# Semaphore lifetime across the phases of a decoder-layer kernel, and the order of the final loads and stores in the expert phase

A Trainium2 kernel in raw Bass, reviewed for correctness before it was run.

## The reference

~~~python
import numpy as np
import jax
import jax.numpy as jnp
def _softmax(x, axis=-1):
    return jax.nn.softmax(x, axis=axis)
def _gelu(x):
    return jax.nn.gelu(x, approximate=True)
def _silu(x):
    return jax.nn.silu(x)
def _sigmoid(x):
    return jax.nn.sigmoid(x)
def _layernorm(x, axis=-1, eps=1e-05):
    m = jnp.mean(x, axis=axis, keepdims=True)
    v = jnp.var(x, axis=axis, keepdims=True)
    return (x - m) / jnp.sqrt(v + eps)
def _scatter_add(tgt, idx, src, axis=0):
    return tgt.at[idx].add(src)
def _segment_sum(src, seg, n):
    return jax.ops.segment_sum(src, seg, n)
kernel_name = 'mk_decoder_preln_d1_seqx_r2_27368e'
def setup_inputs(seed: int=0):
    np.random.seed(seed)
    _w = jnp.asarray
    def _rec_inputs():
        import jax
        import jax.numpy as jnp
        _rk = jax.random.key(seed)
        x = -0.0002928 + 1 * jax.random.normal(jax.random.fold_in(_rk, 1), (4, 1024, 512), jnp.float32)
        _lenS = 1024 - jax.random.randint(jax.random.fold_in(_rk, 7), (4,), 0, max(1, 1024 // 4) + 1, jnp.int32)
        _lenS2 = 1601 - jax.random.randint(jax.random.fold_in(_rk, 8), (4,), 0, max(1, 1601 // 4) + 1, jnp.int32)
        _ctx_1024P = jax.random.normal(jax.random.fold_in(_rk, 11), (4, 16, 512), jnp.float32)
        _ctx_1024c = jax.random.dirichlet(jax.random.fold_in(_rk, 511), 0.3 * jnp.ones((16,), jnp.float32), (4, 1601))
        _ctx_1024t = jnp.einsum('bsk,bkd->bsd', _ctx_1024c, _ctx_1024P)
        _ctx_1024t = _ctx_1024t * jax.lax.rsqrt(jnp.mean(jnp.square(_ctx_1024t)) + 1e-12) * 0.953939
        ctx_1024 = -1.39393e-06 + 0.999914 * (_ctx_1024t + 0.3 * jax.random.normal(jax.random.fold_in(_rk, 611), (4, 1601, 512), jnp.float32))
        _validS = jnp.arange(1024)[None, :] < _lenS[:, None]
        _validS2 = jnp.arange(1601)[None, :] < _lenS2[:, None]
        _causal = jnp.tril(jnp.ones((1024, 1024), dtype=bool))
        mask_1x1xSxS2_ik0 = jnp.where(jnp.broadcast_to(_validS2[0:1, None, None, :], (1, 1, 1024, 1601)), 0, 1).astype(jnp.int32)
        return (x, ctx_1024, mask_1x1xSxS2_ik0)
    x, ctx_1024, mask_1x1xSxS2_ik0 = _rec_inputs()
    def _L0_attn_setup():
        import jax, jax.numpy as jnp
        import numpy as np
        B, S, D, DV = (1, 2048, 512, 512)
        key = jax.random.key(seed)
        kq, kk, kv, ks, kp = jax.random.split(key, 5)
        return {'q': jax.random.normal(kq, (B, S, D), dtype=jnp.float32), 'k': jax.random.normal(kk, (B, S, D), dtype=jnp.float32), 'v': jax.random.normal(kv, (B, S, DV), dtype=jnp.float32), 'scale_factor': jax.random.normal(ks, (1,), dtype=jnp.float32), 'dropout_p': jax.random.uniform(kp, (1,), dtype=jnp.float32)}
    _L0_attn_all = _L0_attn_setup()
    _L0_attn_in = {k: v for k, v in _L0_attn_all.items() if k in ('k', 'v', 'scale_factor', 'dropout_p')}
    del _L0_attn_all
    def _L0_xattn_setup():
        import jax, jax.numpy as jnp
        import numpy as np
        D = 512
        H = 16
        DK = D // H
        B = 1
        S = 2048
        def _split_heads(x):
            b, s, _ = x.shape
            return x.reshape(b, s, H, DK).transpose(0, 2, 1, 3)
        key = jax.random.key(seed)
        ks = jax.random.split(key, 12)
        scale = 1.0 / np.sqrt(D)
        inp = {'Q': jax.random.normal(ks[0], (B, S, D), jnp.float32), 'K': jax.random.normal(ks[1], (B, S, D), jnp.float32), 'V': jax.random.normal(ks[2], (B, S, D), jnp.float32), 'Wq_w': jax.random.normal(ks[3], (D, D), jnp.float32) * scale, 'Wq_b': jax.random.normal(ks[4], (D,), jnp.float32) * scale, 'Wk_w': jax.random.normal(ks[5], (D, D), jnp.float32) * scale, 'Wk_b': jax.random.normal(ks[6], (D,), jnp.float32) * scale, 'Wv_w': jax.random.normal(ks[7], (D, D), jnp.float32) * scale, 'Wv_b': jax.random.normal(ks[8], (D,), jnp.float32) * scale, 'Wo_w': jax.random.normal(ks[9], (D, D), jnp.float32) * scale, 'Wo_b': jax.random.normal(ks[10], (D,), jnp.float32) * scale, 'mask': jnp.tril(jnp.ones((S, S), jnp.int32))[None, None, :, :]}
        return inp
    _L0_xattn_all = _L0_xattn_setup()
    _L0_xattn_in = {k: v for k, v in _L0_xattn_all.items() if k in ('Wq_w', 'Wq_b', 'Wk_w', 'Wk_b', 'Wv_w', 'Wv_b', 'Wo_w', 'Wo_b')}
    del _L0_xattn_all
    def _L0_ffn_setup():
        import jax, jax.numpy as jnp
        import numpy as np
        B, T, C, H, E, K = (4, 512, 512, 512, 8, 2)
        def _swiglu(x):
            a, b = jnp.split(x, 2, axis=-1)
            return jax.nn.silu(a) * b
        key = jax.random.key(seed)
        ks = jax.random.split(key, 6)
        s = 0.02
        x = jax.random.normal(ks[0], (B, T, C), jnp.float32)
        w_shared_in = jax.random.normal(ks[1], (C, 2 * H), jnp.float32) * s
        w_shared_out = jax.random.normal(ks[2], (H, C), jnp.float32) * s
        w1_shared = jax.random.normal(ks[3], (C, 2 * H), jnp.float32) * s
        w2 = jax.random.normal(ks[4], (E, H, C), jnp.float32) * s
        w_gate = jax.random.normal(ks[5], (C, E), jnp.float32) * s
        gate_bias = jnp.zeros((E,), jnp.float32)
        return {'x': x, 'w_shared_in': w_shared_in, 'w_shared_out': w_shared_out, 'w1_shared': w1_shared, 'w2': w2, 'w_gate': w_gate, 'gate_bias': gate_bias}
    _L0_ffn_all = _L0_ffn_setup()
    _L0_ffn_in = {k: v for k, v in _L0_ffn_all.items() if k in ('w_shared_in', 'w_shared_out', 'w1_shared', 'w2', 'w_gate', 'gate_bias')}
    del _L0_ffn_all
    return {'x': x, 'ctx_1024': ctx_1024, 'mask_1x1xSxS2_ik0': mask_1x1xSxS2_ik0, 'L0_attn_k': _L0_attn_in['k'], 'L0_attn_v': _L0_attn_in['v'], 'L0_attn_scale_factor': _L0_attn_in['scale_factor'], 'L0_attn_dropout_p': _L0_attn_in['dropout_p'], 'L0_xattn_Wq_w': _L0_xattn_in['Wq_w'], 'L0_xattn_Wq_b': _L0_xattn_in['Wq_b'], 'L0_xattn_Wk_w': _L0_xattn_in['Wk_w'], 'L0_xattn_Wk_b': _L0_xattn_in['Wk_b'], 'L0_xattn_Wv_w': _L0_xattn_in['Wv_w'], 'L0_xattn_Wv_b': _L0_xattn_in['Wv_b'], 'L0_xattn_Wo_w': _L0_xattn_in['Wo_w'], 'L0_xattn_Wo_b': _L0_xattn_in['Wo_b'], 'L0_ffn_w_shared_in': _L0_ffn_in['w_shared_in'], 'L0_ffn_w_shared_out': _L0_ffn_in['w_shared_out'], 'L0_ffn_w1_shared': _L0_ffn_in['w1_shared'], 'L0_ffn_w2': _L0_ffn_in['w2'], 'L0_ffn_w_gate': _L0_ffn_in['w_gate'], 'L0_ffn_gate_bias': _L0_ffn_in['gate_bias']}
def reference(x, ctx_1024, mask_1x1xSxS2_ik0, L0_attn_k, L0_attn_v, L0_attn_scale_factor, L0_attn_dropout_p, L0_xattn_Wq_w, L0_xattn_Wq_b, L0_xattn_Wk_w, L0_xattn_Wk_b, L0_xattn_Wv_w, L0_xattn_Wv_b, L0_xattn_Wo_w, L0_xattn_Wo_b, L0_ffn_w_shared_in, L0_ffn_w_shared_out, L0_ffn_w1_shared, L0_ffn_w2, L0_ffn_w_gate, L0_ffn_gate_bias):
    import jax
    import jax.numpy as jnp
    def _L0_attn_ref(q, k, v, scale_factor, dropout_p):
        import jax, jax.numpy as jnp
        import numpy as np
        B, S, D, DV = (1, 2048, 512, 512)
        b, s, d = q.shape
        step = s // 4
        scale = q[:, ::step].reshape(b, -1)
        qk = jnp.einsum('bsd,btd->bst', q, k)
        scaled_qk = qk * scale[:, None, :]
        softmax_qk = jax.nn.softmax(scaled_qk, axis=-1)
        return jnp.einsum('bst,btv->bsv', softmax_qk, v)
    def _L0_xattn_ref(Q, K, V, Wq_w, Wq_b, Wk_w, Wk_b, Wv_w, Wv_b, Wo_w, Wo_b, mask):
        import jax, jax.numpy as jnp
        import numpy as np
        D = 512
        H = 16
        DK = D // H
        B = 1
        S = 2048
        def _split_heads(x):
            b, s, _ = x.shape
            return x.reshape(b, s, H, DK).transpose(0, 2, 1, 3)
        q = _split_heads(Q @ Wq_w.T + Wq_b)
        k = _split_heads(K @ Wk_w.T + Wk_b)
        v = _split_heads(V @ Wv_w.T + Wv_b)
        scores = jnp.einsum('bhqd,bhkd->bhqk', q, k) / np.sqrt(DK).astype(np.float32)
        scores = jnp.where(mask == 0, jnp.float32(-1000000000.0), scores)
        attn = jax.nn.softmax(scores, axis=-1)
        out = jnp.einsum('bhqk,bhkd->bhqd', attn, v)
        out = out.transpose(0, 2, 1, 3).reshape(Q.shape[0], Q.shape[1], D)
        return out @ Wo_w.T + Wo_b
    def _L0_ffn_ref(x, w_shared_in, w_shared_out, w1_shared, w2, w_gate, gate_bias):
        import jax, jax.numpy as jnp
        import numpy as np
        B, T, C, H, E, K = (4, 512, 512, 512, 8, 2)
        def _swiglu(x):
            a, b = jnp.split(x, 2, axis=-1)
            return jax.nn.silu(a) * b
        Bx, Tx, Cx = x.shape
        S = Bx * Tx
        fx = x.reshape(S, Cx)
        shared_out = _swiglu(fx @ w_shared_in) @ w_shared_out
        logits = fx @ w_gate + gate_bias
        probs = jax.nn.softmax(logits, axis=-1)
        top_val, top_idx = jax.lax.top_k(probs, K)
        wdense = jnp.zeros((S, E), probs.dtype).at[jnp.arange(S)[:, None], top_idx].add(top_val)
        hid = _swiglu(fx @ w1_shared)
        routed_out = jnp.zeros_like(shared_out)
        for e in range(E):
            routed_out = routed_out + wdense[:, e:e + 1] * (hid @ w2[e])
        return (shared_out + routed_out).reshape(Bx, Tx, Cx)
    x = x + _L0_attn_ref(_layernorm(x, axis=-1), L0_attn_k, L0_attn_v, L0_attn_scale_factor, L0_attn_dropout_p)
    x = x + _L0_xattn_ref(_layernorm(x, axis=-1), ctx_1024, ctx_1024, L0_xattn_Wq_w, L0_xattn_Wq_b, L0_xattn_Wk_w, L0_xattn_Wk_b, L0_xattn_Wv_w, L0_xattn_Wv_b, L0_xattn_Wo_w, L0_xattn_Wo_b, mask_1x1xSxS2_ik0)
    x = x + _L0_ffn_ref(_layernorm(x, axis=-1), L0_ffn_w_shared_in, L0_ffn_w_shared_out, L0_ffn_w1_shared, L0_ffn_w2, L0_ffn_w_gate, L0_ffn_gate_bias)
    return x
_drawn_inputs = setup_inputs
def setup_inputs(seed=0):
    import zlib
    import numpy as np
    out = dict(_drawn_inputs(seed))
    spreads = {'L0_ffn_gate_bias': (0.0, 0.8)}
    factors = {'L0_xattn_Wq_b': 8.0,
     'L0_xattn_Wk_b': 64.0,
     'L0_ffn_w1_shared': 5.968,
     'L0_ffn_w2': 6.032,
     'L0_ffn_w_gate': 6.998,
     'L0_ffn_w_shared_in': 8.0,
     'L0_ffn_w_shared_out': 8.0}
    for name, (base, spread) in spreads.items():
        noise = np.random.default_rng([zlib.crc32(name.encode()), seed]).standard_normal(out[name].shape)
        drawn = base * np.exp(spread * noise) if base else spread * noise
        out[name] = jnp.asarray(drawn.astype(out[name].dtype))
    for name, factor in factors.items():
        out[name] = (out[name] * factor).astype(out[name].dtype)
    return out
~~~

## The kernel before

This version failed with a semaphore race:

~~~text
SemaphoreRace: SP (I-76) increments semaphore 106:sas_k_loaded0 from 0 to 16 but is not ordered after Pool (I-72), which cleared it: on hardware the increment may land before that and be discarded.
~~~

Parts that the change does not touch are left out, as marked.

~~~python
import concourse.bass as bass
from concourse import mybir
from concourse.alu_op_type import AluOpType as ALU
from contextlib import ExitStack
import itertools
import numpy as np
F32 = mybir.dt.float32
F32R = mybir.dt.float32r
BF16 = mybir.dt.bfloat16
I32 = mybir.dt.int32
U32 = mybir.dt.uint32
ACT = mybir.ActivationFunctionType
AX = mybir.AxisListType
ds = bass.ds
P = 128
B, S, D = 4, 1024, 512
TOK = B * S
DC = D // P
T1 = 2048
T1C = T1 // P
S2 = 1601
H, DK = 16, 32
E = 8
BANK = 512
EPS = 1e-5
LOWEST = -3.0e38
def words(ap):
    return ap.bitcast(F32)
def matmul3(pe, out, left, right, start, stop):
    (lh, ll), (rh, rl) = left, right
    pe.matmul(out, lh, rh, start=start, stop=False)
    pe.matmul(out, lh, rl, start=False, stop=False)
    return pe.matmul(out, ll, rh, start=False, stop=stop)
def allocator(ctx, nc, tag):
    def sb(name, shape, dt=F32):
        return ctx.enter_context(nc.sbuf_tensor(f"{tag}_{name}", shape, dt))
    def ps(name, shape, dt=F32):
        return ctx.enter_context(nc.psum_tensor(f"{tag}_{name}", shape, dt))
    mine = []
    def sem(name):
        mine.append(nc.alloc_semaphore(f"{tag}_{name}"))
        return mine[-1]
    ctx.callback(lambda: nc.clear_and_free_semaphores(mine) if mine else None)
    return sb, ps, sem
def make_identity(nc, ident, ident_b):
    with ExitStack() as ctx:
        _, _, sem = allocator(ctx, nc, "id")
        made = sem("made")
        with nc.Block() as block:
            @block.gpsimd
            def _(pool):
                pool.memset(ident[:, :], 0.0).then_inc(made, 1)
                pool.wait_ge(made, 1)
                pool.affine_select(out=ident[:, :], in_=ident[:, :], compare_op=ALU.not_equal,
                                   fill=1.0, base=0, pattern=[[-1, P]], channel_multiplier=1).then_inc(made, 1)
                pool.wait_ge(made, 2)
                pool.tensor_copy(ident_b[:, :], ident[:, :]).then_inc(made, 1)
def tokens(ap):
    return ap.rearrange("(t p) n -> t p n", p=P)
def one(ap, i):
    return ap[ds(i, 1)].squeeze(0)
def self_attention(nc, ident, x, k, v, x1):
    NB = T1 // BANK
    KB = BANK // P
    tiles = TOK // P
    with ExitStack() as keep:
        sb, _, _ = allocator(keep, nc, "sa")
        kT = [sb(f"kT_{part}", [P, DC, T1], F32R) for part in ("high", "low")]
        vs = [sb(f"v_{part}", [P, T1C, D], F32R) for part in ("high", "low")]
        scale = sb("scale", [P, B, NB, D])
        self_attention_setup(nc, ident, x, k, v, kT, vs, scale)
        self_attention_loop(nc, ident, x, x1, kT, vs, scale, NB, KB, tiles)
def self_attention_setup(nc, ident, x, k, v, kT, vs, scale):
    G, TILES, V_TILES, BANKS = B * 4, 4, 4, 8
    K_PARTS, V_PARTS = T1C // TILES, T1C // V_TILES
    rows_of_scale = x.rearrange("b (j r) n -> (b j) r n", j=4)[:, 0, :]
    k_rows = k[0].rearrange("(n r p) d -> n p r d", p=P, r=TILES)
    v_rows = v[0].rearrange("(n r p) d -> n p r d", p=P, r=V_TILES)
    with ExitStack() as ctx:
        sb, ps, sem = allocator(ctx, nc, "sas")
        k_in, banks = [sb(f"k_in{i}", [P, TILES, D]) for i in range(2)], ps("banks", [P, BANKS, DC, P])
        v_in = [sb(f"v_in{i}", [P, V_TILES, D]) for i in range(2)]
        stats = sb("stats", [P, G, 6])
        mean_var = sb("mean_var", [P, G, 2])
        var, rstd, power = sb("var", [P, G]), sb("rstd", [P, G]), sb("power", [P, G])
        k_loaded = [sem(f"k_loaded{i}") for i in range(2)]
        turned, k_high, k_low = sem("turned"), sem("k_high"), sem("k_low")
        v_loaded = [sem(f"v_loaded{i}") for i in range(2)]
        v_low = [sem("v_low_dve"), sem("v_low_pool")]
        v_high, s_loaded = sem("v_high"), sem("s_loaded")
        chain, pow_set, root = sem("chain"), sem("pow_set"), sem("root")
        groups = scale[:, :, :, :].rearrange("p b j d -> p (b j) d")
        def k_tile(part, n, r):
            first = (TILES * n + r) * P
            return kT[part][:, :, first:first + P]
        def v_tiles(part, n):
            return vs[part][:, n * V_TILES:(n + 1) * V_TILES, :]
        def low_v(eng, n):
            eng.wait_ge(v_high, n + 1)
            eng.tensor_tensor(v_tiles(1, n), v_in[n % 2][:, :, :], words(v_tiles(0, n)), ALU.subtract).then_inc(v_low[n % 2], 1)
        with nc.Block() as block:
# ... lines 102 to 152 left out
            def _(dve):
# ... lines 154 to 172 left out
                for g in range(G):
                    dve.tensor_scalar(groups[:, g, :], groups[:, g, :], mean_var[:, g, 0:1],
                                      rstd[:, g:g + 1], ALU.subtract, ALU.mult).then_inc(chain, 1)
                    if g == G // 2:
                        low_v(dve, 2)
def self_attention_loop(nc, ident, x, x1, kT, vs, scale, NB, KB, tiles):
    x_t, x1_t = tokens(x.rearrange("b s n -> (b s) n")), tokens(x1)
    with ExitStack() as ctx:
        sb, ps, sem = allocator(ctx, nc, "sal")
        x_norm, x_add = sb("x_norm", [P, D]), sb("x_add", [P, D])
        normed = sb("normed", [P, D])
# ... lines 184 to 211 left out
        with nc.Block() as block:
            @block.sync
            def _(sp):
# ... lines 215 to 225 left out
                load_norm(1)
                with sp.Fori(0, tiles - 2) as t:
                    load_norm(t + 2)
                    load_add(t)
                    store(t)
                for t in (tiles - 2, tiles - 1):
                    load_add(t)
                    store(t)
                sp.wait_ge(stored, 16 * (tiles + 2))
            @block.gpsimd
            def _(pool):
                pool.sem_inc(root, 2)
                pool.memset(power[:, :], -0.5).then_inc(constant, 1)
                pool.wait_ge(constant, 1)
                with pool.Fori(0, tiles) as t:
                    pool.wait_ge(stat, t + 1)
                    pool.tensor_tensor(rstd[:, :], var[:, :], power[:, :], ALU.pow).then_inc(root, 1)
            @block.tensor
            def _(pe):
# ... lines 245 to 294 left out
                turn(1)
                with pe.Fori(0, tiles - 2) as t:
                    tile(t, 2)
                tile(tiles - 2, 1)
                tile(tiles - 1, 0)
            @block.scalar
            def _(act):
# ... lines 302 to 326 left out
                exp(0)
                with act.Fori(0, tiles - 2) as t:
                    tile(t, 2)
                tile(tiles - 2, 1)
                tile(tiles - 1, 0)
            @block.vector
            def _(dve):
# ... lines 334 to 400 left out
                low_n(1)
                with dve.Fori(0, tiles - 2) as t:
                    tile(t, 2)
                tile(tiles - 2, 1)
                tile(tiles - 1, 0)
BLOCKS = 4
FULL = 3
TILES = [FULL] * (BLOCKS - 1) + [FULL + 1]
TILES_B = sum(TILES)
KEYS = [FULL * P] * (BLOCKS - 1) + [S2 - (BLOCKS - 1) * FULL * P]
MASKED = -1e9
QT = S // P
KT = (S2 + P - 1) // P
LAST = S2 - (KT - 1) * P
assert TILES_B == KT
class MaskPreparation:
    ROUNDS = [(0, 8), (8, KT)]
# ... lines 418 to 431 left out
    def vector(self, dve, t):
        dve.wait_ge(self.raw_in, 16 * (t + 1))
        dve.tensor_scalar(self.zero[:, :], self.raw[:, :], 0.0, None, ALU.is_equal).then_inc(self.zeroed, 1)
        dve.wait_ge(self.zeroed, t + 3)
        dve.tensor_reduce(self.none[:, :], self.zero[:, :], AX.X, ALU.min)
# ... lines 437 to 443 left out
        dve.wait_ge(self.kept, t + 2)
        dve.tensor_scalar(self.tile[:, :], self.zero[:, :], self.weight[:, 0:1], None, ALU.mult).then_inc(self.weighted, 1)
    def transposes(self, pe, t, part):
        pe.wait_ge(self.weighted, t + 1)
# ... lines 448 to 455 left out
    def copies(self, act, t, part):
# ... lines 457 to 460 left out
        if part == 0:
            act.activation(self.any_key[:, here], self.some_ps[:, 0:P], ACT.Copy)
            act.activation(self.mask_q[:, ds(t, 1), :].squeeze(1), self.tile[:, :], ACT.Copy).then_inc(self.kept, 1)
        else:
            act.activation(self.mask_t[0:LAST, KT - 1, here], self.turned_ps[0:LAST, KT - 1 - first, :], ACT.Copy)
        act.drain()
        act.activation(self.mask_t[:, first:whole, here], self.turned_ps[:, 0:whole - first, :], ACT.Copy).then_inc(self.copied, 1)
def split_weights(nc, ident, tag, weights, outs):
    with ExitStack() as ctx:
        sb, ps, sem = allocator(ctx, nc, tag)
        rows = sb("rows", [P, len(weights), DC, D])
        banks = ps("banks", [P, len(weights) * DC, DC, P])
# ... lines 473 to 497 left out
def context_keys_values(nc, ident, ident_b, context, Wk, bk, Wv, bv, mask, masks, kT_out, v_out):
    steps = B * BLOCKS
    with ExitStack() as keep:
# ... lines 501 to 504 left out
        with ExitStack() as ctx:
            sb, ps, sem = allocator(ctx, nc, "cxl")
            k_bias, v_bias = sb("k_bias", [P, DC]), sb("v_bias", [P, D])
            rows = sb("rows", [P, 2, 4, D])
            WIDE = max(KEYS) + 1
# ... lines 510 to 523 left out
            def even(q):
                return KEYS[q] + KEYS[q] % 2
            def size(q, r):
                return P if r < FULL else LAST
            def span(q):
                return slice(q * FULL * P, q * FULL * P + KEYS[q])
            def before(b, q):
                return TILES_B * b + (FULL * q if q >= 0 else -TILES[q])
            def row_parts(dram, b, q, tile):
                first = q * FULL * P
# ... lines 534 to 541 left out
            def loops(eng, body):
                def batch(b, last):
                    for q in range(BLOCKS):
                        def following(n):
                            return (b, q + n) if q + n < BLOCKS else None if last else (b + 1, q + n - BLOCKS)
                        body(b, q, following)
                with eng.Fori(0, B - 1) as b:
                    batch(b, False)
                batch(B - 1, True)
            with nc.Block() as block:
# ... lines 552 to 585 left out
                def rows_arrived(b, q):
                    return (2 + q % 2) * b + q // 2 + 1 + (q == BLOCKS - 1)
                @block.gpsimd
                def _(pool):
# ... lines 590 to 703 left out
class LayerNorm:
# ... lines 705 to 725 left out
    def normalize(self, dve, out, rows, s):
        dve.wait_ge(self.root, s + 3)
        for r in range(self.R):
            last = dve.tensor_scalar(out[:, r, :], rows[:, r, :], self.mean_var[:, r, 0:1], self.rstd[:, r:r + 1],
                                     ALU.subtract, ALU.mult)
        return last
def project_queries(nc, ident, x1, Wq, bq, any_key, qT_out):
    steps = TOK // BANK
    R = BANK // P
    x_rows = x1.rearrange("(s r p) n -> s p r n", p=P, r=R)
    with ExitStack() as keep:
        sb, _, _ = allocator(keep, nc, "pq")
        wq = [sb(f"wq_{part}", [P, DC, D], F32R) for part in ("high", "low")]
        split_weights(nc, ident, "pqw", [Wq], [wq])
        with ExitStack() as ctx:
            sb, ps, sem = allocator(ctx, nc, "pql")
            q_bias = sb("q_bias", [P, DC])
            rows = [sb(f"rows{i}", [P, R, D]) for i in range(2)]
# ... lines 744 to 886 left out
GROUPS = D // P
GH = H // GROUPS
PAIRS = GH // 2
def cross_attention(nc, ident, ident_b, kT, qT, v, mask_q, mask_t, row, oT):
    HALF = S // BANK
    units = B * GROUPS * HALF
    QB = BANK // P
    MB, MKEYS = 4, 402
    MFIRST = [0, 400, 800, S2 - MKEYS]
    SLOTS = GH * QB * MB
    SLOTS_OF = [2, 7, 8, 8, 8, 8, 8, 8, 7] + [0] * (KT - 9)
    SLOT_OF = [sum(SLOTS_OF[:n]) for n in range(KT + 1)]
    assert SLOT_OF[KT] == SLOTS
    TURN = 9
    OWN = {"pool": tuple(range(9)), "dve": (9, 10, 11)}
    POOL_ADDS, DVE_ADDS = len(OWN["pool"]) - 1, len(OWN["dve"])
    RING = 4
    LOADS = 8
    SCALE = float(1.0 / np.sqrt(np.float32(DK)))
    MAXROW = 3 * DK
    ROWS97 = MAXROW + 1
    with ExitStack() as ctx:
# ... lines 909 to 969 left out
        with nc.Block() as block:
# ... lines 971 to 1029 left out
            def _(pe):
# ... lines 1031 to 1056 left out
                def four_heads(total, left, right, start, stop):
                    for j in range(GH):
                        mine = slice(j * DK, (j + 1) * DK)
                        last = pe.matmul(total[mine, :], left(mine), right[j // 2][0:left(mine).shape[0], j % 2, :],
                                         start=start, stop=stop, tile_position=(0, j * DK))
                    return last
                def weigh(u, par, kt, ring):
                    keys = keys_of(kt)
# ... lines 1065 to 1067 left out
                    if kt == KT - 1:
                        pe.wait_ge(sum_kept, u + 2)
                        four_heads(sum_ps, lambda mine: ones[0:keys, :], prob[ring], True, False)
                    four_heads(o_ps, lambda mine: vg[par][0:keys, kt, mine], prob[ring],
                               kt == 0, kt == KT - 1).then_inc(weighed, 1)
                def add_up(u):
                    wait_added(pe, u, OWN["dve"][-1])
                    four_heads(sum_ps, lambda mine: ones[:, :], sums, False, True).then_inc(total_made, 1)
                def unit(u, par, half, at, more):
                    nxt = (par if half == 0 else 1 - par, 1 - half)
                    for kt in range(KT):
                        slots = iter(range(SLOT_OF[kt], SLOT_OF[kt + 1]) if more else ())
                        def between(place):
                            if kt and (place >= 0 or place == -1 and SLOTS_OF[kt] > 7):
# ... lines 1082 to 1110 left out
                for pr in range(PAIRS):
                    score(0, 0, 0, 0, pr, lambda place: None)
                loops(pe, unit)
            @block.scalar
# ... lines 1115 to 1158 left out
           op0=ALU.add, op1=ALU.max, accum_out=maxima[:, j_qt, kb:kb + 1]).then_inc(mx_read, 1)
# ... lines 1160 to 1163 left out
                def add(u, kt, ring, i, pr):
                    if i == 0:
                        dve.wait_ge(pool_added, PAIRS * POOL_ADDS * (u + 1) + 1 + PAIRS * POOL_ADDS)
                    else:
                        dve.wait_ge(dve_added, PAIRS * (DVE_ADDS * u + i) + 1 + PAIRS * DVE_ADDS)
                    dve.wait_ge(exped, PAIRS * (KT * u + kt) + pr + 2 + PAIRS)
                    mine = sums[pr][:, :, :]
                    dve.tensor_tensor(mine, mine, prob[ring][pr][:, :, :], ALU.add).then_inc(dve_added, 1)
                def finish(u, half):
                    dve.wait_ge(sum_kept, u + 3)
# ... lines 1174 to 1178 left out
                def unit(u, par, half, at, more):
                    for slot in range(SLOTS) if more else ():
                        read(u + 1, 1 - half, slot)
                    if more:
# ... lines 1183 to 1198 left out
TOP = 2
HALVES = 2
REGION = TOK // HALVES + P
TILES_H = TOK * TOP // HALVES // P + E - 1
MINE = TOK // P // HALVES
HALF_ROWS = E * REGION + (E - 1) * P
LAST_ROW = HALVES * HALF_ROWS - P
PADS = E + E - 1
CONSTANTS = E + 5 + HALVES * E + 2
class Plan:
    WAYS = 4
    SEMAPHORES = ["scattered", "padded"] + [f"gathered{i}" for i in range(WAYS)]
# ... lines 1211 to 1218 left out
class TileTables:
# ... lines 1220 to 1231 left out
    def fill(self, nc, dve, h, next_row, first_row):
        shape = [P, TILES_H, E - 1]
        ends = self.ends
        def each_tile(ap):
            return ap[:, 0:E - 1].unsqueeze(1).broadcast_to(shape)
        dve.tensor_tensor(self.count[:, :], next_row[:, :], first_row[:, h, :], ALU.subtract)
        dve.drain()
        dve.tensor_scalar(self.count_i[:, :], self.count[:, :], float(P - 1), None, ALU.add)
        dve.drain()
        dve.tensor_scalar(self.whole_i[:, :], self.count_i[:, :], 7, None, ALU.logical_shift_right)
        dve.drain()
        dve.tensor_copy(self.whole[:, :], self.whole_i[:, :])
        dve.drain()
        source = self.whole
        for n in range(3):
# ... lines 1247 to 1250 left out
            source = target
        mine = slice(h * MINE, (h + 1) * MINE)
        in_all = [P, MINE, E]
        dve.tensor_tensor(self.shift[:, :], source[:, :], self.whole[:, :], ALU.subtract)
# ... lines 1255 to 1257 left out
        for k in range(TOP):
            dve.tensor_tensor(self.which[k][:, :, :], self.number[:, 0:E].unsqueeze(1).broadcast_to(in_all),
                              self.plan.chosen[:, k, mine].unsqueeze(2).broadcast_to(in_all), ALU.is_equal)
        dve.tensor_copy(self.from_row[:, :, :], self.plan.place[:, :, mine])
        dve.drain()
        dve.scalar_tensor_tensor(self.shift[:, :], self.shift[:, :], float(P), first_row[:, h, :], ALU.mult, ALU.subtract)
# ... lines 1264 to 1275 left out
        dve.drain()
        dve.tensor_tensor(self.plan.fetch[:, :, mine], self.from_row[:, :, :], self.move[:, :, :], ALU.add)
def hidden_layers(nc, ident, oT, Wo, bo, x1, w_in, w_gate, gate_bias, x2, hT, sorted_in, plan):
    R = BANK // P
    steps = TOK // BANK
    NH = 2 * DC
# ... lines 1282 to 1285 left out
    HALF_STEPS = steps // HALVES
    with ExitStack() as keep:
# ... lines 1288 to 1296 left out
        pieces += [(w_gate.rearrange(by_chunk, p=P), wg[0][:, :, :], wg[1][:, :, :])]
        with ExitStack() as ctx:
            sb, ps, sem = allocator(ctx, nc, "hdl")
            o_bias, g_bias = sb("o_bias", [P, D]), sb("g_bias", [P, E])
            w_raw = [sb(f"w_raw{i}", [P, DC // 2, 2 * D]) for i in range(2)]
            w_loaded, w_high, w_low = [sem(f"w_loaded{i}") for i in range(2)], sem("w_high"), sem("w_low")
            def raw(n):
                m, width = pieces[n][1].shape[1:]
                return w_raw[n % 2][:, 0:m, 0:width] if m <= DC // 2 else w_raw[n % 2][:, 0, 0:m * width].rearrange(
                    "p (m n) -> p m n", m=m)
            o_in = sb("o_in", [P, GROUPS, BANK])
# ... lines 1308 to 1350 left out
            def is_step(s, n):
                return isinstance(s, int) and s == n
            with nc.Block() as block:
                @block.sync
# ... lines 1355 to 1389 left out
                def _(pool):
# ... lines 1391 to 1413 left out
                    def scatter(s):
                        pool.wait_ge(positioned, TOP * (s + 1))
                        for r in range(R):
                            pool.wait_ge(hid, NH * s + r + 4)
                            for k in range(TOP):
                                at = bass.IndirectOffsetOnAxis(plan.place[:, k, R * s + r:R * s + r + 1], 0)
                                pool.indirect_dma_start(out=sorted_in, out_offset=at, in_=hidden[:, r, :],
                                                        in_offset=None).then_inc(plan.scattered, 16)
                    def pad(h):
                        pool.wait_ge(pads_known, h + 1)
                        for e in range(PADS):
                            at = bass.IndirectOffsetOnAxis(pad_rows[:, h, e:e + 1], 0)
                            pool.indirect_dma_start(out=sorted_in, out_offset=at, in_=zeros[:, :],
                                                    in_offset=None).then_inc(plan.padded, 16)
                    pool.sem_inc(sent, 1)
                    pool.wait_ge(setup_in, 32)
# ... lines 1430 to 1440 left out
                def _(pe):
# ... lines 1442 to 1455 left out
                    def pair(s, half, n):
                        pe.wait_ge(hid, NH * s + n + 2)
                        for side in range(2):
                            for dc in range(DC):
                                if n < R:
                                    left = [x[:, dc, n * P:(n + 1) * P] for x in nT[half]]
                                    right = [x[:, dc, side * D:(side + 1) * D] for x in wi[0]]
                                else:
                                    col = side * D + (n - R) * P
                                    left = [x[:, dc, col:col + P] for x in wi[1]]
# ... lines 1466 to 1548 left out
                def _(dve):
# ... lines 1550 to 1567 left out
                    def multiply(s, n):
# ... lines 1569 to 1572 left out
                        dve.wait_ge(silu, NH * s + n + 1)
                        made = hidden[:, n, :] if n < R else hidden_t[:, n - R, :]
                        dve.tensor_tensor(made, gated[n % 2][:, :], pair_ps[n % 2][:, 1, :], ALU.mult).then_inc(hid, 1)
                    def shift(s):
# ... lines 1577 to 1582 left out
                        for r in range(R):
                            last = dve.tensor_scalar(logits[:, r, :], logits[:, r, :], top[:, r:r + 1], None,
                                                     ALU.subtract)
                        last.then_inc(shifted, 1)
                    def route(s):
# ... lines 1588 to 1592 left out
                        for r in range(R):
                            dve.tensor_scalar(probs[:, r, :], probs[:, r, :], inv_sums[:, r:r + 1], None, ALU.mult)
                        dve.drain()
                        for r in range(R):
# ... lines 1597 to 1625 left out
                    def close(h):
                        dve.tensor_scalar(pad_from[:, :], next_row[:, :], behind[:, 0:1], None, ALU.add)
                        dve.drain()
                        dve.tensor_copy(pad_rows[:, h, 0:E], pad_from[:, :])
# ... lines 1630 to 1678 left out
def experts(nc, ident, hT, x2, shared, sorted_in, sorted_out, w_out, w2, plan, y):
    tiles = TOK // P
    FIRST = tiles // HALVES
    RING, OUTS, WAYS, SUMS, STAGES, LAG = 4, 4, Plan.WAYS, 8, 3, 4
    ROUTED = FIRST
    SHARED = ROUTED + HALVES * TILES_H
    COMBINED_BY = {4 + 2 * t: t for t in range(FIRST)}
    parts = ("high", "low")
    x_t, y_t, shared_t = tokens(x2), tokens(y), tokens(shared)
    with ExitStack() as ctx:
        sb, ps, sem = allocator(ctx, nc, "ex")
        wo = [sb(f"wo_{part}", [P, DC, D], F32R) for part in parts]
        wx = [sb(f"wx_{part}", [P, E, DC, D], F32R) for part in parts]
        sources = [w.rearrange("(c p) n -> p c n", p=P) for w in [w_out] + [w2[e] for e in range(E)]]
        w_in = [sb(f"w_in{i}", [P, DC, D]) for i in range(STAGES)]
        def weight(part, o):
            return wo[part][:, :, :] if o == 0 else wx[part][:, o - 1, :, :]
        src = [sb(f"src{i}", [P, D]) for i in range(RING)]
        h = [[sb(f"h_{part}{i}", [P, DC, P], F32R) for part in parts] for i in range(2)]
# ... lines 1698 to 1702 left out
        def fetched(t, k):
            return w_in[t % WAYS // 2][:, TOP * (t % 2) + k, :]
        w_loaded = [sem(f"w_loaded{i}") for i in range(STAGES)]
        w_high, w_low = sem("w_high"), [sem("w_low_dve"), sem("w_low_pool")]
# ... lines 1707 to 1726 left out
        def half_stored(h, slot):
            return sum((ROUTED + n) % RING == slot for n in range((h + 1) * TILES_H))
        with nc.Block() as block:
            @block.sync
            def _(sp):
                def load_weight(o):
                    if o >= STAGES:
                        sp.wait_ge(w_low[(o - STAGES) % 2], (o - STAGES) // 2 + 1)
                    sp.dma_start(w_in[o % STAGES][:, :, :], sources[o]).then_inc(w_loaded[o % STAGES], 16)
                def load_shared(g, t):
                    sp.wait_ge(low, g + 1)
                    sp.dma_start(src[g % RING][:, :], one(hT, t).rearrange("p c n -> p (c n)")).then_inc(src_in[g % RING], 16)
                def load_routed(half, first, i, slot):
                    row = sp.value_load(plan.row[0:1, half, ds(i, 1)], min_val=0, max_val=LAST_ROW)
                    sp.wait_ge(low, first + i + 1)
                    sp.dma_start(src[slot][:, :], sorted_in[ds(row, P), :]).then_inc(src_in[slot], 16)
                def load_part(t):
                    if t >= RING:
                        sp.wait_ge(part_out[t % RING], 16 * (t // RING))
                    sp.dma_start(acc[t % RING][:, :], one(x_t, t)).then_inc(part_in[t % RING], 16)
                def store_part(t):
                    sp.wait_ge(part_made, t + 1)
                    sp.dma_start(one(shared_t, t), acc[t % RING][:, :]).then_inc(part_out[t % RING], 16)
                def load_sum(t):
                    if t >= SUMS:
                        sp.wait_ge(sum_out[t % SUMS], 16 * (t // SUMS))
                    source = shared_t if t < FIRST else x_t
                    sp.dma_start(sums[t % SUMS], one(source, t)).then_inc(sum_in[t % SUMS], 16)
                def store_sum(t):
                    sp.wait_ge(summed, t + 1)
                    sp.dma_start(one(y_t, t), sums[t % SUMS]).then_inc(sum_out[t % SUMS], 16)
                for t in range(FIRST):
                    if t < len(sources):
                        load_weight(t)
                    load_shared(t, t)
                    load_part(t)
                    if t >= 2:
                        store_part(t - 2)
                for i in range(2):
                    load_routed(0, ROUTED, i, (ROUTED + i) % RING)
                for t in (FIRST - 2, FIRST - 1):
                    store_part(t)
                through(sp, ROUTED + 2, TILES_H - 2, lambda i, slot, turn: load_routed(0, ROUTED, i + 2, slot))
                for st in part_out:
                    sp.wait_ge(st, 16 * (FIRST // RING))
                for i in range(TILES_H):
                    first = ROUTED + TILES_H
                    load_routed(1, first, i, (first + i) % RING)
                    if i in COMBINED_BY:
                        t = COMBINED_BY[i]
                        load_sum(t)
                        if t >= LAG:
                            store_sum(t - LAG)
                for t in range(FIRST, tiles):
                    load_shared(SHARED + t - FIRST, t)
                    load_sum(t)
                    store_sum(t - LAG)
                for t in range(tiles - LAG, tiles):
                    store_sum(t)
                for st in sum_out:
                    sp.wait_ge(st, 16 * (tiles // SUMS))
            @block.gpsimd
            def _(pool):
                for o in range(1, len(sources), 2):
                    split_low(pool, o)
                pool.wait_ge(w_low[0], len(sources) // 2 + 1)
                for t in range(tiles):
                    if t % FIRST == 0:
                        for slot, st in enumerate(rows_out):
                            pool.wait_ge(st, 16 * (half_stored(t // FIRST, slot) + 1))
                    if t >= WAYS:
                        pool.wait_ge(plan.gathered[t % WAYS], 16 * TOP * (t // WAYS))
                        pool.wait_ge(summed, t - WAYS + 1)
                    for k in range(TOP):
                        at = bass.IndirectOffsetOnAxis(plan.fetch[:, k, t:t + 1], 0)
                        pool.indirect_dma_start(out=fetched(t, k), out_offset=None, in_=sorted_out[t // FIRST],
                                                in_offset=at).then_inc(plan.gathered[t % WAYS], 16)
            @block.tensor
            def _(pe):
                def turn_rows(g, slot, turn):
                    pe.wait_ge(src_in[slot], 16 * (turn + 1))
                    pe.wait_ge(low, g - 1 + RING)
                    for c in range(DC):
                        last = pe.transpose(turn_ps[slot % 2][:, c, :], src[slot][:, c * P:(c + 1) * P], ident[:, :])
                    last.then_inc(turned, 1)
                def product(g, slot, right):
                    pe.wait_ge(low, g + 1 + RING)
                    for c in range(DC):
                        last = matmul3(pe, out_ps[slot][:, :], [x[:, c, :] for x in h[slot % 2]], right(c),
                                       c == 0, c == DC - 1)
                    last.then_inc(multiplied, 1)
                def shared_product(g):
                    product(g, g % RING, lambda c: [w[:, c, :] for w in wo])
                def routed_product(half, i, slot):
                    n = half * TILES_H + i
                    e = pe.value_load(plan.expert[0:1, half, ds(i, 1)], min_val=0, max_val=E - 1)
                    pe.wait_ge(kept, n + 1)
                    product(ROUTED + n, slot, lambda c: [w[:, ds(e, 1), c, :].squeeze(1) for w in wx])
                def routed(half, count):
                    first = ROUTED + half * TILES_H
                    def body(i, slot, turn):
                        turn_rows(first + i + 1, (slot + 1) % RING, turn + (slot + 1) // RING)
                        routed_product(half, i, slot)
# ... lines 1830 to 1843 left out
                routed_product(1, TILES_H - 1, (SHARED - 1) % RING)
                for t in range(FIRST, tiles):
                    if t == FIRST:
                        pe.wait_ge(kept, HALVES * TILES_H + OUTS)
# ... lines 1848 to 1851 left out
            def _(act):
# ... lines 1853 to 1888 left out
                keep(1, TILES_H - 1, (SHARED - 1) % RING, (SHARED - 1) // RING)
                for g in range(SHARED + 1, SHARED + tiles - FIRST):
                    high_shared(g)
            @block.vector
            def _(dve):
# ... lines 1894 to 1912 left out
                def combine(t):
                    if t < FIRST:
                        dve.wait_ge(sum_in[t % SUMS], 16 * (t // SUMS + 1))
                    else:
                        dve.wait_ge(drawn, t - FIRST + 1)
                    dve.wait_ge(plan.gathered[t % WAYS], 16 * TOP * (t // WAYS + 1))
# ... lines 1919 to 1922 left out
                                             ALU.mult, ALU.add).then_inc(summed, 1)
                dve.sem_inc(low, RING)
                low_shared(0)
                split_low(dve, 0)
                for t in range(FIRST):
                    if t + 1 < FIRST:
                        low_shared(t + 1)
                    if t + 1 < len(sources) and (t + 1) % 2 == 0:
                        split_low(dve, t + 1)
                    add_part(t)
                through(dve, ROUTED, TILES_H, lambda i, slot, turn: low_routed(ROUTED + i, slot))
                for i in range(TILES_H):
                    g = ROUTED + TILES_H + i
                    low_routed(g, g % RING)
                    if i in COMBINED_BY:
                        combine(COMBINED_BY[i])
                low_shared(SHARED)
                for t in range(FIRST, tiles):
                    if t + 1 < tiles:
                        low_shared(SHARED + t + 1 - FIRST)
                    draw(t)
                    if t - LAG >= FIRST:
                        combine(t - LAG)
                for t in range(tiles - LAG, tiles):
                    combine(t)
def decoder_layer(nc, x, context, mask, k, v, Wq, bq, Wk, bk, Wv, bv, Wo, bo, w_shared_in, w_shared_out, w1, w2,
                  w_gate, gate_bias, y):
    def dram(name, shape, dt=F32):
        return nc.dram_tensor(name, shape, dt).ap()
    x1, x2 = dram("x1", [TOK, D]), dram("x2", [TOK, D])
    kT = [dram(f"kT_{part}", [B, D, S2]) for part in ("high", "low")]
    qT = [dram(f"qT_{part}", [B, D, S]) for part in ("high", "low")]
    values = dram("values", [B, GROUPS, S2, P])
    row = dram("row", [H, P])
    oT = dram("oT", [B * GROUPS, P, S])
    hT = dram("hT", [TOK // P, P, DC, P])
    shared = dram("shared", [TOK // 2, D])
    sorted_in = dram("sorted_in", [HALVES * HALF_ROWS, D])
    sorted_out = [dram(f"sorted_out{h}", [TILES_H * P, D]) for h in range(HALVES)]
    by_group = "b (g p) n -> (b g) p n"
    with ExitStack() as ctx:
        def sb(name, shape, dt=F32):
            return ctx.enter_context(nc.sbuf_tensor(name, shape, dt))
        ident, ident_b = sb("ident", [P, P]), sb("ident_b", [P, P], BF16)
        row_sems = [ctx.enter_context(nc.semaphore(name)) for name in Plan.SEMAPHORES]
        make_identity(nc, ident, ident_b)
        self_attention(nc, ident, x, k, v, x1)
        with ExitStack() as masks:
            mask_q = masks.enter_context(nc.sbuf_tensor("mask_q", [P, QT, S2], BF16))
            mask_t = masks.enter_context(nc.sbuf_tensor("mask_t", [P, KT, S], BF16))
            with nc.sbuf_tensor("any_key", [P, S], F32) as any_key:
                context_keys_values(nc, ident, ident_b, context, Wk, bk, Wv, bv, mask, (mask_q, mask_t, any_key), kT, values)
                project_queries(nc, ident, x1, Wq, bq, any_key, qT)
            cross_attention(nc, ident, ident_b, [a.rearrange(by_group, p=P) for a in kT],
                            [a.rearrange(by_group, p=P) for a in qT], values.rearrange("b g n p -> (b g) n p"),
                            mask_q, mask_t, row, oT)
        plan = Plan(sb, row_sems)
        hidden_layers(nc, ident, oT, Wo, bo, x1, [w1, w_shared_in], w_gate, gate_bias, x2, hT, sorted_in, plan)
        experts(nc, ident, hT, x2, shared, sorted_in, sorted_out, w_shared_out, w2, plan, y)
INPUTS = ["x", "ctx_1024", "mask_1x1xSxS2_ik0", "L0_attn_k", "L0_attn_v", "L0_xattn_Wq_w", "L0_xattn_Wq_b",
          "L0_xattn_Wk_w", "L0_xattn_Wk_b", "L0_xattn_Wv_w", "L0_xattn_Wv_b", "L0_xattn_Wo_w", "L0_xattn_Wo_b",
          "L0_ffn_w_shared_in", "L0_ffn_w_shared_out", "L0_ffn_w1_shared", "L0_ffn_w2", "L0_ffn_w_gate",
          "L0_ffn_gate_bias"]
def kernel(**inputs):
    import concourse.bacc as bacc
    from concourse.bass_utils import run_bass_kernel_spmd
    nc = bacc.Bacc("TRN2", target_bir_lowering=False, num_devices=1)
    arrays, args = {}, []
    for name in INPUTS:
        a = np.ascontiguousarray(inputs[name])
        arrays[f"in_{name}"] = a
        args.append(nc.dram_tensor(f"in_{name}", a.shape, mybir.dt.from_np(a.dtype), kind="ExternalInput").ap())
    y = nc.dram_tensor("out_y", [TOK, D], F32, kind="ExternalOutput").ap()
    decoder_layer(nc, *args, y)
    result = run_bass_kernel_spmd(nc, [arrays], core_ids=[0])
    return result.results[0]["out_y"].reshape(B, S, D)
~~~

## The change

Phases no longer clear and free their semaphores on exit. Every phase up to cross-attention takes fresh ones, and a single Pool clear followed by an all-engine barrier returns them before the hidden-layer and expert phases. In the expert phase, SP stores each finished sum tile six tiles behind its load instead of four, so that loads of later tiles are issued before SP waits for the vector engine's combined result.

~~~diff
--- before.py
+++ after.py
@@ -35,14 +35,14 @@
     def sb(name, shape, dt=F32):
         return ctx.enter_context(nc.sbuf_tensor(f"{tag}_{name}", shape, dt))
     def ps(name, shape, dt=F32):
         return ctx.enter_context(nc.psum_tensor(f"{tag}_{name}", shape, dt))
-    mine = []
     def sem(name):
-        mine.append(nc.alloc_semaphore(f"{tag}_{name}"))
-        return mine[-1]
-    ctx.callback(lambda: nc.clear_and_free_semaphores(mine) if mine else None)
+        return nc.alloc_semaphore(f"{tag}_{name}")
     return sb, ps, sem
+def clear_semaphores(nc, earlier):
+    nc.clear_and_free_semaphores(nc.allocated_since(earlier))
+    nc.all_engine_barrier()
 def make_identity(nc, ident, ident_b):
     with ExitStack() as ctx:
         _, _, sem = allocator(ctx, nc, "id")
         made = sem("made")
@@ -1774,15 +1774,15 @@
                     load_routed(1, first, i, (first + i) % RING)
                     if i in COMBINED_BY:
                         t = COMBINED_BY[i]
                         load_sum(t)
-                        if t >= LAG:
-                            store_sum(t - LAG)
+                        if t >= LAG + 2:
+                            store_sum(t - LAG - 2)
                 for t in range(FIRST, tiles):
                     load_shared(SHARED + t - FIRST, t)
                     load_sum(t)
-                    store_sum(t - LAG)
-                for t in range(tiles - LAG, tiles):
+                    store_sum(t - LAG - 2)
+                for t in range(tiles - LAG - 2, tiles):
                     store_sum(t)
                 for st in sum_out:
                     sp.wait_ge(st, 16 * (tiles // SUMS))
             @block.gpsimd
@@ -1964,8 +1964,9 @@
         def sb(name, shape, dt=F32):
             return ctx.enter_context(nc.sbuf_tensor(name, shape, dt))
         ident, ident_b = sb("ident", [P, P]), sb("ident_b", [P, P], BF16)
         row_sems = [ctx.enter_context(nc.semaphore(name)) for name in Plan.SEMAPHORES]
+        earlier = nc.snapshot_sems()
         make_identity(nc, ident, ident_b)
         self_attention(nc, ident, x, k, v, x1)
         with ExitStack() as masks:
             mask_q = masks.enter_context(nc.sbuf_tensor("mask_q", [P, QT, S2], BF16))
@@ -1975,8 +1976,9 @@
                 project_queries(nc, ident, x1, Wq, bq, any_key, qT)
             cross_attention(nc, ident, ident_b, [a.rearrange(by_group, p=P) for a in kT],
                             [a.rearrange(by_group, p=P) for a in qT], values.rearrange("b g n p -> (b g) n p"),
                             mask_q, mask_t, row, oT)
+        clear_semaphores(nc, earlier)
         plan = Plan(sb, row_sems)
         hidden_layers(nc, ident, oT, Wo, bo, x1, [w1, w_shared_in], w_gate, gate_bias, x2, hT, sorted_in, plan)
         experts(nc, ident, hT, x2, shared, sorted_in, sorted_out, w_shared_out, w2, plan, y)
 INPUTS = ["x", "ctx_1024", "mask_1x1xSxS2_ik0", "L0_attn_k", "L0_attn_v", "L0_xattn_Wq_w", "L0_xattn_Wq_b",
~~~

## The check

The check is the build for the chip, then a run in the instruction-level simulator with its race detector on. The run must end, and the outputs must be finite and agree with the reference within bounds. The ways it can end:

A. it passes
B. a data race: two accesses to the same memory (SBUF, PSUM or DRAM) that nothing orders, a PSUM bank conflict among them
C. a semaphore race: a wait that different increments can meet, or an increment or clear that is not ordered with a wait and can change what the wait sees
D. deadlock or hang: instructions wait on each other for ever, whether the build finds the cycle, the simulator stops, or the run times out
E. NaN or inf turns up in an output or on the way
F. wrong values: finite, but they differ from the reference by more than the check allows
G. a read of memory that was never written or still holds another tile's data, or an access out of bounds
H. the build refuses the kernel: no space, an operand or instruction that the hardware rules do not allow, or a check of the builder such as low-precision accumulation
I. the chip stops the program with an error

## The review, before the run

**Clear against later increments.** The reported race was a Pool clear with nothing between it and SP's first DMA on the reused number 106. `allocator` now only allocates, so no number is reused from identity through cross-attention. The one reuse comes after `clear_semaphores`, where `nc.all_engine_barrier()` follows the clear. Every increment in `hidden_layers` is therefore ordered after it.

**Clear against earlier waits and increments.** The clear follows the exit of cross-attention's `nc.Block()`. The kernel already relies on block exits to order SBUF reuse between phases. SP's DMA increments also need a wait before the clear. The visible self-attention tail has one, `sp.wait_ge(stored, 16 * (tiles + 2))`. The cross-attention and context tails are not shown.

**What is cleared.** `earlier` is taken after `row_sems`, so the plan's scattered, padded and gathered semaphores survive. Barrier semaphores must predate the snapshot, or they would be cleared as well. The middle of a kernel is otherwise a safe place for this.

**Semaphore supply.** The Trainium skill's overview page gives 256 per core. The first number after the six row semaphores is 106, so about 150 may remain if numbers ascend.
- The first half holds 1 for identity and 14 for `sas`. The loop, context, mask, two weight splits, queries and cross-attention add 87. It fits.
- The second half needs about 85 to 90; experts alone has `src_in` 4, `rows_out` 4, `part_in`/`part_out` 8 and `sum_in`/`sum_out` 16.

**Expert stores, counts.** `FIRST` = 16, `tiles` = 32, `SUMS` = 8, and the store distance is 6.
- The first loop stores 0..9 (t = 6..15), the second stores 10..25, and the tail stores 26..31. Each tile is stored once.
- Each slot receives four stores, so `sp.wait_ge(st, 16 * (tiles // SUMS))` = 64 matches.

**Slot reuse.** `load_sum(t)` waits for the store of t-8. That store is issued in SP's step t-2, so it already precedes the wait. A load of t+8 cannot start before store t completes, so `sum_in[t % SUMS]` at `16 * (t // SUMS + 1)` is unambiguous.

**Circular waits.**
- With distance 4, SP at t=20 waited for `combine(16)`. DVE reaches that only after `low_shared(SHARED + 5)`, whose load SP issues at t=21. That is a cycle.
- With distance 6, SP at t=22 waits for `combine(16)`. DVE's step 20 needs loads up to `SHARED + 5`, issued at t=21. In general, step t needs only the load of t-1, so the cycle is gone.
- In the routed half, SP at i=4+2t waits for the combine done at i-12, with all loads through i issued.
- Pool's gather of t waits for `summed` at t-3, which is `combine(t - 4)`. DVE performs that earlier.
- DVE's block on the first gather at i=4 needs only half 0 stored. Half 0's low parts are already done.

**Gather buffers.** `fetched` reuses `w_in[0]` and `w_in[1]`. Pool waits for five DVE splits and then for `rows_out`. `rows_out` should imply that the weights, Pool's split of o=7 included, were consumed.

**Initial credits.** `dve.sem_inc(low, RING)` and `pool.sem_inc(root, 2)` come from the engine that makes the later increments. `low >= g + 1` frees ring slot g-4, and `kept` at 78 + 4 is the full count.

**Numerics, layout and shapes.** The change touches none. The high/low three-product matmul is unchanged.

**Least trusted.** The earlier run stopped at SP's first DMA, so that version shows nothing about later phases under the detector. A shared DMA semaphore or an unwaited increment in an unseen part could still surface. The semaphore count of the first half comes next. Nothing visible supports either fault.

Chances: A 57%, B 8%, C 13%, D 8%, E 1%, F 4%, G 2%, H 6%, I 1%.

Forecast: A

## The result

The version passed the check. It also gave the right result on a Trainium2 chip.

## Why

**The reported race.** The version before stopped because SP's I-76 incremented semaphore 106 (`sas_k_loaded0`) and was not ordered after Pool's I-72, which had cleared it. In that version each allocator cleared and freed its semaphores on exit. The name fits a number handed from one phase to the next: `k_loaded` is the first semaphore that `self_attention_setup` asks for.

`allocator` no longer clears or frees, so no number returns to the pool between `earlier = nc.snapshot_sems()` and the end of cross-attention. The one place of reuse is `clear_semaphores`. There `nc.all_engine_barrier()` follows `nc.clear_and_free_semaphores(nc.allocated_since(earlier))`, so no engine can reach an increment in `hidden_layers` before the clear is done. Without the barrier, that boundary would have the shape that the failed run reported (not run).

**What must survive the clear.** `row_sems` is allocated before the snapshot. The scattered, padded and gathered semaphores are therefore neither cleared nor given to another user, and `Plan(sb, row_sems)` can count on them in both later phases. With the snapshot one line higher, they would have been cleared and freed although both later phases still need them (not run).

**Supply.** Keeping every semaphore through cross-attention costs numbers, out of the 256 per core that the Trainium skill's overview page gives, of which some are reserved. The build accepted it. The exact count is not shown.

**SP against DVE in the last loop.** With `FIRST` = 16 and the old distance of 4, SP's step t = 20 issues `load_shared(SHARED + 4, 20)` and `load_sum(20)`. It then waits in `store_sum(16)` for `summed` to reach 17. The load for `SHARED + 5` comes after that wait, in step 21. DVE's step 20 runs `low_shared(SHARED + 5)`, then `draw(20)`, then `combine(16)`. If `low_shared(g)` depends on the load of g, as the counters imply, SP waits for a combine that stands behind a load which SP has not yet issued. Its body is not printed, and the earlier run stopped long before this point, so that deadlock is reasoning only (not run).

With distance 6, SP waits for `combine(16)` in step 22, after the load for `SHARED + 5` in step 21. The loads and waits in between do not close another loop. The load for `SHARED + 5` needs `low` at `SHARED + 6`. With the four initial credits that means the low part of `SHARED + 1`, which DVE makes in step 16. `store_sum(15)` in step 21 needs `combine(15)`, done at i = 34 of the second routed half.

**The upper limit.** `load_sum(t)` waits for the store of t − 8, since `SUMS` is 8. At distance 6 that store is issued in step t − 2, ahead of the wait. At distance 8 it would stand behind the wait in the same step, and SP would block itself (not run). On the lines shown, distances 5 to 7 fit between the two limits.

**Counts.** The routed half stores tiles 0 to 9, the last loop 10 to 25 and the tail 26 to 31. That is 32 stores, four for each of eight slots, so the final wait for `16 * (tiles // SUMS)` = 64 is met exactly.

**Not settled.** No run separates the two changes. Whether the semaphore change alone would have passed is unknown.

## On a chip

The semaphores of the hidden-layer and expert phases are no longer cleared at the end, and the skill's DMA page asks for a semaphore at 0 at its first DMA use. Whether the launch path resets them before a second launch is shown by nothing above; the one chip result reported is right.

## The review in hindsight

The review was right. Two steps decided it. The first is that the only reuse of numbers "comes after `clear_semaphores`, where `nc.all_engine_barrier()` follows the clear", which answers the reported error directly. The second is its walk through SP and DVE with numbers: "With distance 6, SP at t=22 waits for `combine(16)`. DVE's step 20 needs loads up to `SHARED + 5`, issued at t=21." That answered the cycle between SP and DVE in the last loop, and the slot check against `SUMS` closed the other side.

It was also correct that the failed run proves nothing about later phases. One real gap remains: it did not note that the semaphores of the last two phases are now left uncleared at the end. This check did not depend on that.

## What to carry to other kernels

When semaphore numbers are cleared and handed to a later phase, look for something that orders every engine's next increment after the clear, and for something that orders the clear after every earlier wait and increment, DMA completions included. Check too that the snapshot that bounds the clear leaves out semaphores still in use. When a store is moved relative to loads on one queue, write out both queues' steps with numbers: the store's wait must come after every load its producer needs, and the store must still be issued before the load that waits for its slot.
